# A change to a kernel

A Trainium2 kernel in raw Bass. Each change is traced through the code before it is run; then its result is given, and at the end why.

## The inputs

From the reference program:

~~~python
kernel_name = 'mk_conv_preact_d2_conv_nchw16_35c695'
~~~

The reference program's inputs, by name, type and shape:

~~~text
x: float32 [8, 16, 512, 512]
L0_conv_w_fft_real: float32 [16, 16, 3, 3, 3]
L0_conv_w_fft_imag: float32 [16, 16, 3, 3, 3]
L0_conv_rot_w: float32 [3, 16]
L0_conv_rot_b: float32 [3]
L0_conv_bn_gamma: float32 [3]
L0_conv_bn_beta: float32 [3]
L1_conv_weight: float32 [16, 16, 3, 3]
~~~

## The kernel

This version passes the check below. Parts that the changes do not touch are left out, as marked.

~~~python
from contextlib import ExitStack
import concourse.bass as bass
from concourse import mybir
F32 = mybir.dt.float32
F16 = mybir.dt.float16
BF16 = mybir.dt.bfloat16
I32 = mybir.dt.int32
ALU = mybir.AluOpType
ACT = mybir.ActivationFunctionType
AX = mybir.AxisListType
B, C, H, W = 8, 16, 512, 512
P = 128
NPIX = H * W
GROUP = 2
K3 = 27
PITCH = W // 2 + 1
TROWS = H // 4 + 1
FOUT = TROWS * PITCH
FIN = (TROWS + 1) * PITCH + 1
BANK = 512
CB = 2
CH = CB * BANK
NFULL = FOUT // CH
NCH = NFULL + 1
TAIL = FOUT - NFULL * CH
EDGE = TAIL + PITCH + 2
ROWS_CH = 4
ALL = B * NCH
PASSES = [(whl, xhl, dj) for whl, xhl in ((0, 0), (1, 0), (0, 1)) for dj in range(2)]
NX = 4
NO = 3
AHEAD = 4
LAG = NCH + 2
RING = NCH + 4
RCOLS = RING * CH
NXT = PITCH + 3
SLOTS = 4
TRAIL = 2
GN_EPS, BN_EPS = 1e-5, 1e-5
YS = 16.0
WS = 64.0
X1S = YS * WS
HS = 4.0
VALID = NPIX // 8
PXP = NPIX // P
ACHUNK = 2048
NACH = PXP * C // ACHUNK
ASLOTS = 8
AROUND = 4
ABLK = ACHUNK // P
AS = 2.0 ** -8
_COLS = [("gm", 128), ("id0", 256), ("id1", 256), ("pmask", 2), ("row0", 1), ("rown", 1)]
_FIRST = [("mask_g", 128), ("fold", 16), ("rep", 128), ("pair", 16), ("id16", 16),
          ("ones", 128), ("u", 9), ("v", 9), ("cm", 4), ("sm", 3), ("image", 8)]
def places(table):
    at, found = 0, {}
    for name, width in table:
        found[name] = (at, at + width)
        at += width
    return found, at
COL, NCONST = places(_COLS)
FCOL, NFIRST = places(_FIRST)
JOBS = []
JOB0, JOB1 = {}, {}
for _g in range(ALL + LAG):
    if _g < ALL:
        JOB0[_g] = len(JOBS)
        JOBS.append((0, _g))
    if _g >= LAG:
        JOB1[_g - LAG] = len(JOBS)
        JOBS.append((1, _g - LAG))
def l1_chunk(h):
    k = h % NCH
    return NFULL if k == 0 else k - 1
def conv_program(nc, x_pix, x_tiles, wf, rotw, small, w1band, consts, firsts, out):
    ctx = ExitStack()
    with ctx:
        def sb(name, shape, dt=F32):
            return ctx.enter_context(nc.sbuf_tensor(name, shape, dt))
        def sem(name):
            return ctx.enter_context(nc.semaphore(name))
        big = sb("x1", [P, RCOLS])
        x1 = big[:, :].bitcast(F16).rearrange("p (f n) -> p f n", f=2)
        nat = sb("nat", [P, 2, NX * CH + NXT], F16)
        xin = sb("xin", [P, NX, CH])
        outb = sb("outb", [P, NO, CH])
        wc0 = sb("wc0", [P, 2, 2, 2, 2, 64], F16)
        wc1 = sb("wc1", [P, 2, 2, 2, 2, 64], F16)
        cst = sb("cst", [P, NCONST])
        w32 = sb("w32", [P, 256])
        w132 = sb("w132", [P, 256])
        wtmp = sb("wtmp", [P, 256])
        wtmp1 = sb("wtmp1", [P, 256])
        id1s = sb("id1s", [P, 256])
        stats = sb("stats", [P, (CB * NFULL + 1) * 6])
        gnp = sb("gnp", [P, 6, B])
        sm = sb("sm", [P, 40])
        bias = sb("bias", [P, 4])
        chl = sb("chl", [P, 2], F16)
        smallp = sb("smallp", [P, 9])
        rw = sb("rw", [C, 3])
        ps = ctx.enter_context(nc.psum_tensor("ps", [P, 8, BANK], F32))
        psf = ps[:, :, :].rearrange("p a b -> p (a b)")
        taps = nc.dram_tensor("taps_scratch", [B, C, 5, 5, C], F32).ap()
        at_ = [0]
        def early(width, parts=P):
            a = at_[0]
            at_[0] = a + width
            return big[0:parts, a:a + width]
        apix = early(ASLOTS * ACHUNK).rearrange("p (s n) -> p s n", s=ASLOTS)
# ... lines 111 to 115 left out
        TAPS_AT = at_[0]
        early(at_[0] % 2)
        alo = early(AROUND * ACHUNK // 2).bitcast(BF16).rearrange("p (s k c) -> p s k c", s=AROUND, k=ABLK)
        ahi = early(AROUND * ABLK * (P + 2) // 2).bitcast(F16).rearrange("p (s k c) -> p s k c", s=AROUND, k=ABLK)
# ... lines 120 to 123 left out
        zc = early(384)
        assert at_[0] <= RCOLS
        TAPS_SLOT = min((TAPS_AT - 256) // (CH // 2), RING - 1)
        def c(name, parts=P):
            if name in COL:
                a, z = COL[name]
                return cst[0:parts, a:z]
            a, z = FCOL[name]
            return first[0:parts, a:z]
# ... lines 133 to 146 left out
        w_in = sem("w_in")
        pad_done = sem("pad_done")
        hi0_ready = sem("hi0_ready")
        lo0_ready = sem("lo0_ready")
        w0_ready = sem("w0_ready")
        lower_done = sem("lower_done")
        pe_done = sem("pe_done")
        summed = sem("summed")
        hi1_ready = sem("hi1_ready")
        lo1_done = sem("lo1_done")
        wrapped = sem("wrapped")
        st_in = sem("st_in")
        st_pe = sem("st_pe")
        st_read = sem("st_read")
        l1_ready = sem("l1_ready")
        bias_ready = sem("bias_ready")
        o_done = sem("o_done")
        out_done = [sem(f"out_done{s}") for s in range(NO)]
        dve_step = sem("dve_step")
        pool_step = sem("pool_step")
        passed = sem("passed")
        def hold(eng, signal, value):
            eng.wait_ge(signal, value)
            eng.sem_inc(passed, 1)
        block = ctx.enter_context(nc.Block())
        def taps_out(eng, b, signal):
            for row in range(3):
                eng.dma_start(taps[b, :, 1 + row, 1:4, :].rearrange("c q o -> q c o"),
                              tapsb[9 * b + 3 * row:9 * b + 3 * row + 3, :].rearrange("q (c o) -> q c o", c=C)
                              ).then_inc(signal, 16)
        def reads(n):
            return CH if n < NFULL else TAIL + 1
        def writes(n):
            return CH if n < NFULL else TAIL
        def banks_of(n):
            return (reads(n) + BANK - 1) // BANK
        def psum_of(job, width):
            at_ = (job % SLOTS) * CH
            return psf[:, at_:at_ + width]
        def x1_slot(g):
            return (g % RING) * CH
        @block.sync
        def _(sp):
            for dst, src in ((cst[:, :], consts), (first, firsts), (rw[:, :], rotw), (smallp[:, :], small),
                             (wfs, wf), (w132[:, :], w1band)):
                sp.dma_start(dst, src).then_inc(const_in, 16)
            with sp.Fori(0, B) as b:
                with sp.Fori(0, NACH // ASLOTS) as jj:
                    for s in range(ASLOTS):
                        k = b * NACH + jj * ASLOTS + s
                        hold(sp, a_lo, k + 1)
                        sp.dma_start(apix[:, s, :], x_pix[b, :, bass.ds((jj * ASLOTS + s) * ACHUNK, ACHUNK)]
                                     ).then_inc(a_in[s], 16)
            def load_x(g):
                b, n = divmod(g, NCH)
                if g >= NX:
                    sp.wait_ge(lo0_ready, g - NX + 1)
                sp.dma_start(xin[:, g % NX, 0:writes(n)], x_tiles[b, :, n * CH:n * CH + writes(n)]
                             ).then_inc(x_in[g % NX], 16)
            for g in range(NX):
                load_x(g)
            hold(sp, zve, Z_ZPAD)
            sp.dma_start(taps.rearrange("b c p q o -> (b c) (p q o)"), zpad).then_inc(zdma, 16)
            hold(sp, zdma, 16)
            hold(sp, zve, Z_TAPS)
            def load_weights(b):
                for half in range(2):
                    for r in range(2):
                        for ci in range(2):
                            g = ((half * 2 + r) * 2 + ci) * C
                            for rows, m in (((r, 4), 0),) if half == 0 else (((2 + r, 2), 0), ((r, 2), 128)):
                                sp.dma_start(w32[g:g + C, m:m + 64 * rows[1]].rearrange("c (a m) -> c a m", m=64),
                                             taps[b, :, rows[0]:rows[0] + rows[1], ci:ci + 4, :].rearrange(
                                                 "c a q o -> c a (q o)")).then_inc(w_in, 16)
            taps_out(sp, 0, zdma)
            hold(sp, zdma, 16 * 4)
            load_weights(0)
            def store(h):
                b, n = h // NCH, l1_chunk(h)
                sp.wait_ge(o_done, h + 1)
                sp.dma_start(out[b, :, n * CH:n * CH + writes(n)], outb[:, h % NO, 0:writes(n)]
                             ).then_inc(out_done[h % NO], 16)
            for g in range(NX, 2 * NX):
                load_x(g)
            for g in range(ALL + LAG):
                b, n = divmod(g, NCH)
                if g + 2 * NX < ALL:
                    load_x(g + 2 * NX)
                if n == 8 and b < B - 1:
                    sp.wait_ge(w0_ready, b + 1)
                    sp.wait_ge(taps_rest, 16 * 3 * (B - 1))
                    load_weights(b + 1)
                if g >= LAG:
                    store(g - LAG)
            for s in range(NO):
                sp.wait_ge(out_done[s], 16 * ((ALL - s + NO - 1) // NO))
        @block.tensor
        def _(pe):
            pe.sem_inc(a_gram, AROUND)
            pe.wait_ge(a_zero, 1)
            with pe.Fori(0, B // 2) as bb:
                for h in range(2):
# ... lines 249 to 263 left out
                    mm.then_inc(zpe, 1)
            def mm(out_, lhs, rhs, last=True):
                m = nc.tensor.matmul(out_, lhs, rhs, start=True, stop=True)
                if last:
                    m.then_inc(zpe, 1)
# ... lines 269 to 286 left out
            mm(ps[:, 7, 16:24], c("ones", C), zc[0:C, 368:376])
            def quarter(layer, i, n, job, k, half, kind, q, first, last):
                whl, xhl, dj = PASSES[k]
                rows = slice(64 * half, 64 * half + 64)
                w = min(BANK, reads(n) - q * BANK)
                off = q * BANK + dj + (PITCH if half != kind and kind else 0)
                bank = CB * (job % SLOTS) + q
                lhs = (wc0 if layer == 0 else wc1)[rows, (i // NCH) % 2, whl, kind, dj, :]
                if layer == 0:
                    a = (i % NX) * CH + off
                    return nc.tensor.matmul(ps[64 * kind:64 * kind + 64, bank, 0:w], lhs, nat[rows, xhl, a:a + w],
                                            start=first, stop=last)
                a = x1_slot((i // NCH) * NCH + n) + off
                done = 0
                while done < w:
                    z = (a + done) % RCOLS
                    part = min(w - done, RCOLS - z)
                    ins = nc.tensor.matmul(ps[64 * kind:64 * kind + 64, bank, done:done + part], lhs,
                                           x1[rows, xhl, z:z + part], start=first and done == 0, stop=last and done + part == w)
                    done += part
                return ins
            def chunk_of(job):
                layer, i = JOBS[job]
                return i % NCH if layer == 0 else l1_chunk(i)
            def ready(job):
                layer, i = JOBS[job]
                b, k = divmod(i, NCH)
                if layer == 0:
                    pe.wait_ge(lo0_ready, i + 1 if k == NFULL else i + 2)
                    if k == 0:
                        pe.wait_ge(w0_ready, b + 1)
                elif k == 0:
                    pe.wait_ge(wrapped, b + 1)
                    pe.wait_ge(l1_ready, b + 1)
                if job >= SLOTS:
                    layer, i = JOBS[job - SLOTS]
                    if layer == 0:
                        pe.wait_ge(lo1_done, i + 1)
                        if i % NCH == NFULL:
                            pe.wait_ge(st_read, i // NCH + 1)
                    else:
                        pe.wait_ge(o_done, i + 1)
            pe.wait_ge(zve, Z_S)
            banks = [(job, q) for job in range(len(JOBS)) for q in range(banks_of(chunk_of(job)))]
            means = {JOB0[b * NCH + NFULL] + 3: b for b in range(B)}
            for at_ in range(len(banks) + TRAIL):
                if at_ < len(banks):
                    job, q = banks[at_]
                    if q == 0:
                        ready(job)
                    if q == banks_of(chunk_of(job)) - 1 and job in means:
                        b = means[job]
                        pe.wait_ge(st_in, b + 1)
                        nc.tensor.matmul(ps[:, CB * ((job - 3) % SLOTS) + 1, 0:2], c("gm"), sm[:, 12:14],
                                         start=True, stop=True).then_inc(st_pe, 1)
                if at_ >= TRAIL:
                    pe.wait_ge(lower_done, at_ - TRAIL + 1)
                for k in range(len(PASSES)):
                    if at_ < len(banks):
                        layer, i = JOBS[job]
                        for kind in range(2):
                            done = quarter(layer, i, chunk_of(job), job, k, 0, kind, q, k == 0, False)
                        if k == len(PASSES) - 1:
                            done.then_inc(lower_done, 1)
                    if at_ >= TRAIL:
                        job1, q1 = banks[at_ - TRAIL]
                        layer1, i1 = JOBS[job1]
                        for kind in range(2):
                            done = quarter(layer1, i1, chunk_of(job1), job1, k, 1, kind, q1, False,
                                           k == len(PASSES) - 1)
                        if k == len(PASSES) - 1 and q1 == banks_of(chunk_of(job1)) - 1:
                            done.then_inc(pe_done, 1)
        @block.scalar
        def _(act):
            with act.Fori(0, B) as b:
                with act.Fori(0, NACH // ASLOTS) as jj:
                    for s in range(ASLOTS):
                        act.wait_ge(a_in[s], 16 * (b * (NACH // ASLOTS) + jj + 1))
                        act.wait_ge(a_gram, b * NACH + jj * ASLOTS + s + 1)
                        nc.scalar.activation(ahi[:, s % AROUND, :, 0:P], apix[:, s, :].rearrange("p (k c) -> p k c", c=P),
                                             ACT.Identity, scale=AS).then_inc(a_hi, 1)
            act.wait_ge(zve, Z_VAR)
            nc.scalar.activation(zc[0:C, 48:64], zc[0:C, 32:48], ACT.Sqrt).then_inc(zac, 1)
            act.wait_ge(zve, Z_BNVAR)
            nc.scalar.activation(zc[:, 176:179], zc[:, 172:175], ACT.Sqrt).then_inc(zac, 1)
            act.wait_ge(zve, Z_ANGLE)
            nc.scalar.activation(zc[:, 232:240], zc[:, 224:232], ACT.Tanh).then_inc(zac, 1)
            act.wait_ge(zve, Z_COSARG)
            nc.scalar.activation(zc[:, 248:256], zc[:, 240:248], ACT.Sin).then_inc(zac, 1)
            act.wait_ge(zve, Z_PHASE)
            nc.scalar.activation(zc[:, 272:288], zc[:, 256:272], ACT.Sin).then_inc(zac, 1)
            def hi0(g):
                b, n = divmod(g, NCH)
                w = CH if n < NFULL else EDGE
                act.wait_ge(pad_done, g + 1)
                if g >= NX:
                    act.wait_ge(pe_done, JOB0[g - NX] + 1)
                nc.scalar.activation(nat[:, 0, (g % NX) * CH:(g % NX) * CH + w], xin[:, g % NX, 0:w], ACT.Identity,
                                     scale=gnp[:, 1, b:b + 1]).then_inc(hi0_ready, 1)
            def hi1(g):
                b, n = divmod(g, NCH)
                at_ = x1_slot(g)
                if g == TAPS_SLOT:
                    act.wait_ge(taps_rest, 16 * 3 * (B - 1))
                act.wait_ge(summed, g + 1)
                nc.scalar.activation(x1[:, 0, at_:at_ + writes(n)], psum_of(JOB0[g], writes(n)), ACT.Identity,
                                     scale=gnp[:, 5, b:b + 1]).then_inc(hi1_ready, 1)
            def finish(h):
                b, n = h // NCH, l1_chunk(h)
                if h % NCH == 0:
                    act.wait_ge(bias_ready, b + 1)
                if h >= NO:
                    act.wait_ge(out_done[h % NO], 16 * (h // NO))
                act.wait_ge(pe_done, JOB1[h] + 1)
                nc.scalar.activation(outb[:, h % NO, 0:writes(n)], psum_of(JOB1[h], writes(n)), ACT.Identity,
                                     bias=bias[:, b % 2:b % 2 + 1], scale=1.0 / (HS * X1S)).then_inc(o_done, 1)
            act.wait_ge(zve, Z_S)
            for g in range(NX):
                hi0(g)
            for g in range(ALL + LAG):
                if g + NX < ALL:
                    hi0(g + NX)
                if g < ALL:
                    hi1(g)
                if g >= LAG:
                    finish(g - LAG)
        @block.gpsimd
        def _(pool):
            G = nc.gpsimd
            steps = [0]
            def link(ins):
                ins.then_inc(pool_step, 1)
                steps[0] += 1
                pool.wait_ge(pool_step, steps[0])
            def meet(views):
                for a, z in views:
                    last = G.tensor_tensor(z, a, z, ALU.add)
                link(last)
                for a, z in views:
                    last = G.tensor_copy(a, z)
                link(last)
            def column_ends(b, lo, hi):
                base = b * NCH * CH
                t = lo
                while t < hi:
                    lap = [(base + t * PITCH + s) // RCOLS for s in (0, PITCH - 1)]
                    z = t + 1
                    while z < hi and [(base + z * PITCH + s) // RCOLS for s in (0, PITCH - 1)] == lap:
                        z += 1
                    a, e = [(base + t * PITCH + s) % RCOLS for s in (0, PITCH - 1)]
                    span = (z - t - 1) * PITCH + 1
                    meet([(x1[:, part, a:a + span:PITCH], x1[:, part, e:e + span:PITCH]) for part in range(2)])
                    t = z
            def row_ends(b):
                base = b * NCH * CH
                done = 0
                while done < PITCH:
                    a, z = ((base + t * PITCH + done) % RCOLS for t in (0, TROWS - 1))
                    w = min(PITCH - done, RCOLS - a, RCOLS - z)
                    meet([(x1[:, part, a:a + w], x1[:, part, z:z + w]) for part in range(2)])
                    done += w
            pool.wait_ge(zve, Z_TAPS)
            pool.wait_ge(zdma, 16)
            for b in range(1, B):
                taps_out(pool, b, taps_rest)
            for b in range(B):
                rows = 0
                for n in (7, 15, 23, NFULL - 1, NFULL):
                    pool.wait_ge(lo1_done, b * NCH + n + 1)
                    upto = TROWS if n == NFULL else (n + 1) * CH // PITCH
                    column_ends(b, rows, upto)
                    rows = upto
                row_ends(b)
                pool.sem_inc(wrapped, 1)
        @block.vector
        def _(ve):
            V = nc.vector
            ve.sem_inc(a_lo, ASLOTS)
            ve.sem_inc(a_mask, 2)
            V.memset(ahi[:, :, :, P:P + 1], 1.0)
            V.memset(zerof, 0.0).then_inc(a_zero, 1)
            ve.wait_ge(const_in, 16 * 6)
            with ve.Fori(0, B // 2) as bb:
                for h in range(2):
                    b = bb * 2 + h
                    with ve.Fori(0, NACH // ASLOTS) as jj:
                        for s in range(ASLOTS):
                            ve.wait_ge(a_hi, b * NACH + jj * ASLOTS + s + 1)
                            V.scalar_tensor_tensor(alo[:, s % AROUND, :, :], apix[:, s, :].rearrange("p (k c) -> p k c", c=P),
                                                   AS, ahi[:, s % AROUND, :, 0:P], ALU.mult, ALU.subtract).then_inc(a_lo, 1)
                    ve.wait_ge(zpe, b + 1)
                    V.tensor_copy(gtmp, ps[:, h, 0:P]).then_inc(a_part, 1)
                    V.tensor_copy(gcol[:, 0:1], ps[:, h, P:P + 1]).then_inc(a_part, 1)
                    ve.wait_ge(a_part, 3 * b + 2)
                    V.scalar_tensor_tensor(gtmp, ps[:, 2 + h, 0:P], 2.0, gtmp, ALU.mult, ALU.add).then_inc(a_part, 1)
                    V.tensor_tensor(colsum[:, bass.ds(b, 1)], ps[:, 2 + h, P:P + 1], gcol[:, 0:1], ALU.add)
                    hold(ve, a_part, 3 * b + 3)
                    V.tensor_tensor(gmask[:, bass.ds(b, 1), :].rearrange("p b q -> p (b q)"), gtmp,
                                    c("mask_g"), ALU.mult).then_inc(a_mask, 1)
            count = [0]
            def link(ins):
                count[0] += 1
                ins.then_inc(zve, 1)
                ve.wait_ge(zve, count[0])
                return count[0]
            pe_steps = [B]
            act_steps = [0]
            def after_pe():
                pe_steps[0] += 1
                ve.wait_ge(zpe, pe_steps[0])
            def after_act():
                act_steps[0] += 1
                ve.wait_ge(zac, act_steps[0])
            def at(k, n):
                assert k == n, (k, n)
            link(V.memset(zpad, 0.0))
            ve.wait_ge(a_mask, B + 2)
            at(link(V.tensor_scalar(colsum, colsum, 1.0 / (AS * NPIX), None, ALU.mult)), Z_SUMS)
            after_pe()
# ... lines 506 to 511 left out
            diag = wtmp[0:C, 0:B * C].rearrange("p (b c) -> p b c", b=B)
            link(V.tensor_tensor(diag, gram, c("id16", C).unsqueeze(1).to_broadcast([C, B, C]), ALU.mult))
            n = link(V.tensor_reduce(zc[0:C, 8:16], diag, AX.X, ALU.add))
            at(n, Z_MOM)
# ... lines 516 to 524 left out
            def newton(inv, std, var, tmp):
                link(V.reciprocal(inv, std))
                link(V.tensor_tensor(tmp, inv, inv, ALU.mult))
                link(V.tensor_tensor(tmp, tmp, var, ALU.mult))
                link(V.tensor_scalar(tmp, tmp, -0.5, 1.5, ALU.mult, ALU.add))
                link(V.tensor_tensor(inv, inv, tmp, ALU.mult))
# ... lines 531 to 553 left out
            def bo(a):
                return a.rearrange("p (b o) -> p b o", o=3)
            def ob(a):
                return a.rearrange("p (b o) -> p o b", o=3)
# ... lines 558 to 609 left out
            def by_image(a):
                return a.unsqueeze(2).to_broadcast([n2, B, 9])
            def by_tap(a):
                return a.unsqueeze(1).to_broadcast([n2, B, 9])
# ... lines 614 to 628 left out
            def post(ins):
                ins.then_inc(dve_step, 1)
                steps[0] += 1
                return steps[0]
            def after(step):
                ve.wait_ge(dve_step, step)
            def pad(g):
                b, n = divmod(g, NCH)
                mean = gnp[:, 0, b:b + 1]
                slot = xin[:, g % NX, :]
                ve.wait_ge(x_in[g % NX], 16 * (g // NX + 1))
                if n == 0:
                    V.tensor_copy(slot[:, 0:PITCH], mean.to_broadcast([P, PITCH]))
                    lo, rows = PITCH, ROWS_CH - 1
                elif n == NFULL:
                    V.tensor_copy(slot[:, TAIL:EDGE], mean.to_broadcast([P, EDGE - TAIL]))
                    lo, rows = TAIL - PITCH, 1
                else:
                    lo, rows = ROWS_CH * n, ROWS_CH
                V.tensor_copy(slot[:, lo:lo + (rows - 1) * PITCH + 1:PITCH], mean.to_broadcast([P, rows])
                              ).then_inc(pad_done, 1)
            def lo0(g):
                b, n = divmod(g, NCH)
                w = CH if n < NFULL else EDGE
                a = (g % NX) * CH
                ve.wait_ge(hi0_ready, g + 1)
                ins = V.scalar_tensor_tensor(nat[:, 1, a:a + w], xin[:, g % NX, 0:w], gnp[:, 1, b:b + 1],
                                             nat[:, 0, a:a + w], ALU.mult, ALU.subtract)
                if g % NX == 0:
                    after(post(ins))
                    ins = V.tensor_copy(nat[:, :, NX * CH:NX * CH + NXT], nat[:, :, 0:NXT])
                ins.then_inc(lo0_ready, 1)
            def lo1(g):
                b, n = divmod(g, NCH)
                at_ = x1_slot(g)
                ve.wait_ge(hi1_ready, g + 1)
                V.scalar_tensor_tensor(x1[:, 1, at_:at_ + writes(n)], psum_of(JOB0[g], writes(n)), gnp[:, 5, b:b + 1],
                                       x1[:, 0, at_:at_ + writes(n)], ALU.mult, ALU.subtract).then_inc(lo1_done, 1)
            def by_columns(job, lo, rows):
                pairs = bass.AP(tensor=psf.tensor, offset=(job % SLOTS) * CH + lo, ap=[psf.ap[0], [PITCH, rows], [1, 2]])
                return post(V.tensor_tensor(pairs, pairs, c("pmask").unsqueeze(1).to_broadcast([P, rows, 2]), ALU.mult))
            def one_column(job, at_, side):
                one = psum_of(job, CH)[:, at_:at_ + 1]
                return post(V.tensor_tensor(one, one, c("pmask")[:, side:side + 1], ALU.mult))
            def mask(g):
                n, job = g % NCH, JOB0[g]
                ve.wait_ge(pe_done, job + 1)
                if n == 0:
                    row = psum_of(job, CH)[:, 0:PITCH]
                    after(post(V.tensor_scalar(row, row, c("row0"), None, ALU.mult)))
                    one_column(job, 0, 1)
                    return by_columns(job, PITCH - 1, ROWS_CH - 1)
                if n == NFULL:
                    row = psum_of(job, CH)[:, TAIL - PITCH:TAIL]
                    after(post(V.tensor_scalar(row, row, c("rown"), None, ALU.mult)))
                    one_column(job, TAIL - 1, 0)
                    return by_columns(job, TAIL - PITCH - 1, 1)
                return by_columns(job, ROWS_CH * n - 1, ROWS_CH)
            def sums(g):
                n = g % NCH
                acc = psum_of(JOB0[g], CH)
                for k in range((writes(n) + BANK - 1) // BANK):
                    at_ = (n * CB + k) * 6
                    ins = V.bn_stats(stats[:, at_:at_ + 6], acc[:, k * BANK:min((k + 1) * BANK, writes(n))])
                return ins.then_inc(summed, 1)
            def high(dst, src, kind):
                return V.tensor_copy(dst[:, 0, kind].rearrange("p d (a m) -> p a d m", a=2),
                                     src[:, 128 * kind:128 * kind + 128].rearrange("p (a d m) -> p a d m", a=2, d=2))
            def low(dst, src, kind):
                hi, lo = [dst[:, part, kind].rearrange("p d (a m) -> p a d m", a=2) for part in range(2)]
                return V.tensor_tensor(lo, src[:, 128 * kind:128 * kind + 128].rearrange(
                    "p (a d m) -> p a d m", a=2, d=2), hi, ALU.subtract)
            def weights0(b, part):
                if part == 0:
                    ve.wait_ge(w_in, 16 * 12 * (b + 1))
                    after(post(V.tensor_scalar(wtmp[:, :], w32[:, :], gnp[:, 3, b:b + 1], None, ALU.mult)))
                elif part == 1:
                    after(post(V.scalar_tensor_tensor(wtmp[:, :], c("id0"), gnp[:, 2, b:b + 1], wtmp[:, :],
                                                      ALU.mult, ALU.add)))
                elif part == 2:
                    high(wc0[:, b % 2], wtmp, 0)
                    after(post(high(wc0[:, b % 2], wtmp, 1)))
                else:
                    low(wc0[:, b % 2], wtmp, 0)
                    low(wc0[:, b % 2], wtmp, 1).then_inc(w0_ready, 1)
            s1 = {name: sm[:, k:k + 1] for k, name in enumerate(
                ("A1", "V1", "A2", "V2", "E1", "E2", "fA", "fE", "kp", "d", "u", "spare", "A", "Q", "M", "neg", "v", "half",
                 "y", "h", "cc", "alpha"))}
            seed = sm[:, 24:25].bitcast(I32)
            y0 = sm[:, 24:25]
            def most_sums():
                return post(V.bn_aggr(sm[:, 0:2], stats[:, 0:CB * NFULL * 6]))
            def moments(b):
                k1 = post(V.bn_aggr(sm[:, 2:4], stats[:, CB * NFULL * 6:]))
                post(V.tensor_scalar(s1["d"], gnp[:, 0, b:b + 1], -X1S, s1["kp"], ALU.mult, ALU.add))
                k2 = post(V.tensor_scalar(s1["E1"], s1["A1"], s1["A1"], s1["V1"], ALU.mult, ALU.add))
                after(k1)
                k3 = post(V.tensor_scalar(s1["fA"], s1["A2"], TAIL / VALID, s1["A1"], ALU.mult, ALU.add))
                k4 = post(V.tensor_scalar(s1["E2"], s1["A2"], s1["A2"], s1["V2"], ALU.mult, ALU.add))
                after(k3)
                k5 = post(V.tensor_scalar(s1["A"], s1["fA"], s1["d"], None, ALU.subtract))
                after(k4)
                k6 = post(V.tensor_scalar(s1["fE"], s1["E2"], TAIL / VALID, s1["E1"], ALU.mult, ALU.add))
                after(k5)
                k7 = post(V.tensor_scalar(s1["u"], s1["fA"], s1["A"], s1["d"], ALU.add, ALU.mult))
                after(k7)
                V.tensor_scalar(s1["Q"], s1["fE"], s1["u"], None, ALU.subtract).then_inc(st_in, 1)
            def spread(b):
                got = ps[:, CB * (JOB0[b * NCH + NFULL] % SLOTS) + 1, 0:2]
                ve.wait_ge(st_pe, b + 1)
                after(post(V.tensor_copy(s1["M"], got[:, 0:1])))
                V.tensor_scalar(s1["neg"], s1["M"], s1["M"], got[:, 1:2], ALU.mult, ALU.subtract).then_inc(st_read, 1)
                ve.wait_ge(st_read, b + 1)
                k1 = post(V.tensor_scalar(s1["v"], s1["neg"], -1.0, GN_EPS * X1S * X1S, ALU.mult, ALU.add))
                post(V.tensor_scalar(s1["half"], s1["neg"], 0.5, -0.5 * GN_EPS * X1S * X1S, ALU.mult, ALU.add))
                k2 = post(V.tensor_scalar(bias[:, 2 + b % 2:3 + b % 2], s1["M"], 1.0 / X1S, None, ALU.mult))
                after(k1)
                k3 = post(V.tensor_scalar(seed, s1["v"].bitcast(I32), 1, None, ALU.arith_shift_right))
                k4 = post(V.tensor_scalar(s1["cc"], s1["d"], s1["M"], gnp[:, 5, b:b + 1], ALU.add, ALU.mult))
                after(k3)
                k5 = post(V.tensor_scalar(s1["y"].bitcast(I32), seed, -1.0, float(0x5f3759df), ALU.mult, ALU.add))
                after(k4)
                k6 = post(V.tensor_copy(chl[:, 0:1], s1["cc"]))
                after(k6)
                k7 = post(V.tensor_tensor(chl[:, 1:2], s1["cc"], chl[:, 0:1], ALU.subtract))
                after(k7)
                for turn in range(3):
                    after(post(V.tensor_scalar(s1["h"], s1["y"], s1["half"], s1["y"], ALU.mult, ALU.mult)))
                    after(post(V.tensor_scalar(s1["y"], s1["h"], 1.5, s1["y"], ALU.add, ALU.mult)))
                after(post(V.tensor_scalar(s1["alpha"], s1["y"], X1S, gnp[:, 4, b:b + 1], ALU.mult, ALU.mult)))
            def weights1(b):
                at_ = x1_slot(b * NCH + NFULL)
                for part in range(2):
                    V.tensor_copy(x1[:, part, at_ + TAIL:at_ + EDGE], chl[:, part:part + 1].to_broadcast([P, EDGE - TAIL]))
                after(post(V.scalar_tensor_tensor(wtmp1[:, :], w132[:, :], s1["alpha"], id1s[:, :], ALU.mult, ALU.add)))
                high(wc1[:, b % 2], wtmp1, 0)
                after(post(high(wc1[:, b % 2], wtmp1, 1)))
                low(wc1[:, b % 2], wtmp1, 0)
                low(wc1[:, b % 2], wtmp1, 1).then_inc(l1_ready, 1)
            def biased(b):
                h = b * NCH
                ve.wait_ge(pe_done, JOB1[h] + 1)
                V.tensor_scalar(bias[:, b % 2:b % 2 + 1], psum_of(JOB1[h], CH)[:, TAIL:TAIL + 1], -1.0 / (HS * X1S),
                                bias[:, 2 + b % 2:3 + b % 2], ALU.mult, ALU.add).then_inc(bias_ready, 1)
            for g in range(NX):
                pad(g)
            for part in range(4):
                weights0(0, part)
            for g in range(NX):
                lo0(g)
            pad(NX)
            for g in range(ALL + LAG):
                b, n = divmod(g, NCH)
                if g > LAG and (g - LAG - 1) % NCH == 0:
                    biased((g - LAG - 1) // NCH)
                if g >= ALL:
                    continue
                masked = mask(g)
                if n == NFULL:
                    post(V.tensor_copy(s1["kp"], psum_of(JOB0[g], CH)[:, TAIL:TAIL + 1]))
                elif g + NX + 1 < ALL:
                    pad(g + NX + 1)
                after(masked)
                sums(g)
                if n == NFULL:
                    ve.wait_ge(summed, g + 1)
                    moments(b)
                    lo1(g)
                    if g + NX + 1 < ALL:
                        pad(g + NX + 1)
                    if b == 0:
                        lo0(g + NX)
                    spread(b)
                    weights1(b)
                    if b > 0 and g + NX < ALL:
                        lo0(g + NX)
                else:
                    if g + NX < ALL:
                        lo0(g + NX)
                    lo1(g)
                if n == NFULL - 1:
                    after(most_sums())
                if n == 2:
                    after(post(V.tensor_scalar(id1s[:, :], c("id1"), gnp[:, 4, b:b + 1], None, ALU.mult)))
                if b < B - 1 and 14 <= n < 18:
                    weights0(b + 1, n - 14)
Z_ZPAD = 1
Z_SUMS = 2
Z_MOM = Z_SUMS + 4 + 2
Z_VAR = Z_MOM + 5
Z_WA = Z_VAR + 5 + 4 + 3
Z_FORMS = Z_WA + 1 + 6 + 1
Z_BNVAR = Z_FORMS + 2 + 2 + 3 + 2 + 3 + 2 + 2
Z_ANGLE = Z_BNVAR + 5 + 1 + 3 + 1
Z_COSARG = Z_ANGLE + 1
Z_PHASE = Z_COSARG + 2
Z_T = Z_PHASE + 10 + 6 + 3
Z_TAPS = Z_T + 1
Z_MOST = Z_TAPS + 1
Z_BOUND = Z_MOST + 1
Z_S = Z_BOUND + 3
def row_first(band):
    import numpy as np
    return np.ascontiguousarray(band.reshape(P, 2, 2, 2, 32).transpose(0, 1, 3, 2, 4)).reshape(P, 256)
def constants():
# ... lines 834 to 836 left out
    def put(name, a):
        to, (lo, hi) = (k, COL[name]) if name in COL else (early, FCOL[name])
        a = np.asarray(a, np.float32)
        to[0:a.shape[0], lo:hi] = a.reshape(a.shape[0], hi - lo)
    p = np.arange(P)
    ch = p % C
    put("mask_g", (p[:, None] // C) == (p[None, :] // C))
    put("fold", ch[:, None] == np.arange(C)[None, :])
    put("gm", (ch[:, None] // GROUP == ch[None, :] // GROUP) / (8 * GROUP))
    put("rep", np.arange(C)[:, None] == ch[None, :])
    c16 = np.arange(C)
    put("pair", (c16[:, None] // GROUP == c16[None, :] // GROUP) / GROUP)
    put("id16", np.eye(C))
    put("ones", np.ones((P, P)))
    half, r, ci = p // 64, p // 32 % 2, p // 16 % 2
    id0, id1 = np.zeros((P, 2, 2, 64)), np.zeros((P, 2, 2, 64))
    for kind in range(2):
        rows0 = 2 * (half if kind == 0 else 1 - half) + r
        rows1 = 2 * (half if kind == 0 else 1 - half) + 1 - r
        for dj in range(2):
            for m in range(64):
# ... lines 858 to 873 left out
    put("cm", np.tile(np.abs(fs)[:, None] == np.arange(4), (2, 1)))
    put("sm", np.tile((np.abs(fs)[:, None] == np.arange(1, 4)) * np.sign(fs)[:, None], (2, 1)))
# ... lines 876 to 890 left out
    for half in range(2):
# ... lines 892 to 905 left out
def kernel(x, L0_conv_w_fft_real, L0_conv_w_fft_imag, L0_conv_rot_w, L0_conv_rot_b, L0_conv_bn_gamma,
# ... lines 907 to 913 left out
    args = [nc.dram_tensor(name, a.shape, F32, kind="ExternalInput").ap() for name, a in arrays.items()]
    out = nc.dram_tensor("out", (B, P, FOUT), F32, kind="ExternalOutput").ap()
    conv_program(nc, *args, out)
    got = run_bass_kernel_spmd(nc, [arrays], core_ids=[0]).results[0]["out"]
    got = got.reshape(B, 4, 2, C, TROWS, PITCH)[..., :PITCH - 1].transpose(0, 3, 4, 1, 5, 2)
    return np.ascontiguousarray(got.reshape(B, C, 4 * TROWS, W)[:, :, 2:2 + H, :])
~~~

## The check

Each version is built for the chip and then run in the instruction-level simulator with its race detector on. The run must end, and the outputs must be finite and agree with the reference within bounds. A version can fail by a data race, a semaphore race, a deadlock, NaN or inf, wrong values, a read of memory that it has not written, or a refusal by the build. The simulator fills memory that was never written with NaN and refuses most reads of bytes that still belong to an earlier tile.

## Change 1, to the kernel above

~~~diff
--- before.py
+++ after.py
@@ -42,6 +42,9 @@
 X1S = YS * WS
 HS = 4.0
 VALID = NPIX // 8
+PARTS = [(0, 10), (10, 20), (20, NFULL - 1)]
+PART_AT = CB * (NFULL - 1) * 6
+STATS = PART_AT + 3 * len(PARTS) + (CB + 1) * 6
 PXP = NPIX // P
 ACHUNK = 2048
 NACH = PXP * C // ACHUNK
@@ -92,7 +95,7 @@
         wtmp = sb("wtmp", [P, 256])
         wtmp1 = sb("wtmp1", [P, 256])
         id1s = sb("id1s", [P, 256])
-        stats = sb("stats", [P, (CB * NFULL + 1) * 6])
+        stats = sb("stats", [P, STATS])
         gnp = sb("gnp", [P, 6, B])
         sm = sb("sm", [P, 40])
         bias = sb("bias", [P, 4])
@@ -159,6 +162,8 @@
         st_pe = sem("st_pe")
         st_read = sem("st_read")
         l1_ready = sem("l1_ready")
+        seeded = sem("seeded")
+        alpha_ready = sem("alpha_ready")
         bias_ready = sem("bias_ready")
         o_done = sem("o_done")
         out_done = [sem(f"out_done{s}") for s in range(NO)]
@@ -169,6 +174,9 @@
             eng.wait_ge(signal, value)
             eng.sem_inc(passed, 1)
         block = ctx.enter_context(nc.Block())
+        stat = {name: sm[:, k:k + 1] for k, name in enumerate(
+            ("A1", "V1", "fA", "E1", "kp", "d", "u", "spare", "A", "Q", "M", "neg", "v", "half", "seed", "y", "h", "cc",
+             "alpha"))}
         def taps_out(eng, b, signal):
             for row in range(3):
                 eng.dma_start(taps[b, :, 1 + row, 1:4, :].rearrange("c q o -> q c o"),
@@ -337,7 +345,7 @@
                     if q == banks_of(chunk_of(job)) - 1 and job in means:
                         b = means[job]
                         pe.wait_ge(st_in, b + 1)
-                        nc.tensor.matmul(ps[:, CB * ((job - 3) % SLOTS) + 1, 0:2], c("gm"), sm[:, 12:14],
+                        nc.tensor.matmul(ps[:, CB * ((job - 3) % SLOTS) + 1, 0:2], c("gm"), sm[:, 8:10],
                                          start=True, stop=True).then_inc(st_pe, 1)
                 if at_ >= TRAIL:
                     pe.wait_ge(lower_done, at_ - TRAIL + 1)
@@ -457,7 +465,20 @@
                     column_ends(b, rows, upto)
                     rows = upto
                 row_ends(b)
-                pool.sem_inc(wrapped, 1)
+                pool.wait_ge(seeded, b + 1)
+                for turn in range(3):
+                    link(G.tensor_scalar(stat["h"], stat["y"], stat["half"], stat["y"], ALU.mult, ALU.mult))
+                    link(G.tensor_scalar(stat["y"], stat["h"], 1.5, stat["y"], ALU.add, ALU.mult))
+                G.tensor_scalar(stat["alpha"], stat["y"], X1S, gnp[:, 4, b:b + 1], ALU.mult, ALU.mult
+                                ).then_inc(alpha_ready, 1)
+                link(G.tensor_scalar(stat["cc"], stat["d"], stat["M"], gnp[:, 5, b:b + 1], ALU.add, ALU.mult))
+                link(G.tensor_copy(chl[:, 0:1], stat["cc"]))
+                link(G.tensor_tensor(chl[:, 1:2], stat["cc"], chl[:, 0:1], ALU.subtract))
+                at_ = x1_slot(b * NCH + NFULL)
+                for part in range(2):
+                    last = G.tensor_copy(x1[:, part, at_ + TAIL:at_ + EDGE],
+                                         chl[:, part:part + 1].to_broadcast([P, EDGE - TAIL]))
+                last.then_inc(wrapped, 1)
         @block.vector
         def _(ve):
             V = nc.vector
@@ -688,7 +709,7 @@
                 n = g % NCH
                 acc = psum_of(JOB0[g], CH)
                 for k in range((writes(n) + BANK - 1) // BANK):
-                    at_ = (n * CB + k) * 6
+                    at_ = (n * CB + k) * 6 + (3 * len(PARTS) if n >= NFULL - 1 else 0)
                     ins = V.bn_stats(stats[:, at_:at_ + 6], acc[:, k * BANK:min((k + 1) * BANK, writes(n))])
                 return ins.then_inc(summed, 1)
             def high(dst, src, kind):
@@ -711,56 +732,38 @@
                 else:
                     low(wc0[:, b % 2], wtmp, 0)
                     low(wc0[:, b % 2], wtmp, 1).then_inc(w0_ready, 1)
-            s1 = {name: sm[:, k:k + 1] for k, name in enumerate(
-                ("A1", "V1", "A2", "V2", "E1", "E2", "fA", "fE", "kp", "d", "u", "spare", "A", "Q", "M", "neg", "v", "half",
-                 "y", "h", "cc", "alpha"))}
-            seed = sm[:, 24:25].bitcast(I32)
-            y0 = sm[:, 24:25]
-            def most_sums():
-                return post(V.bn_aggr(sm[:, 0:2], stats[:, 0:CB * NFULL * 6]))
+            def part_sums(k):
+                lo, hi = PARTS[k]
+                triple = stats[:, PART_AT + 3 * k:PART_AT + 3 * k + 3]
+                after(post(V.bn_aggr(triple[:, 1:3], stats[:, CB * lo * 6:CB * hi * 6])))
+                return post(V.tensor_scalar(triple[:, 2:3], triple[:, 2:3], float(CH * (hi - lo)), None, ALU.mult))
             def moments(b):
-                k1 = post(V.bn_aggr(sm[:, 2:4], stats[:, CB * NFULL * 6:]))
-                post(V.tensor_scalar(s1["d"], gnp[:, 0, b:b + 1], -X1S, s1["kp"], ALU.mult, ALU.add))
-                k2 = post(V.tensor_scalar(s1["E1"], s1["A1"], s1["A1"], s1["V1"], ALU.mult, ALU.add))
-                after(k1)
-                k3 = post(V.tensor_scalar(s1["fA"], s1["A2"], TAIL / VALID, s1["A1"], ALU.mult, ALU.add))
-                k4 = post(V.tensor_scalar(s1["E2"], s1["A2"], s1["A2"], s1["V2"], ALU.mult, ALU.add))
-                after(k3)
-                k5 = post(V.tensor_scalar(s1["A"], s1["fA"], s1["d"], None, ALU.subtract))
+                post(V.tensor_scalar(stat["d"], gnp[:, 0, b:b + 1], -X1S, stat["kp"], ALU.mult, ALU.add))
+                after(post(V.bn_aggr(sm[:, 0:2], stats[:, PART_AT:])))
+                post(V.tensor_scalar(stat["E1"], stat["A1"], stat["A1"], stat["V1"], ALU.mult, ALU.add))
+                post(V.tensor_scalar(stat["fA"], stat["A1"], FOUT / VALID, None, ALU.mult))
+                k4 = post(V.tensor_scalar(stat["A"], stat["A1"], FOUT / VALID, stat["d"], ALU.mult, ALU.subtract))
                 after(k4)
-                k6 = post(V.tensor_scalar(s1["fE"], s1["E2"], TAIL / VALID, s1["E1"], ALU.mult, ALU.add))
+                k5 = post(V.tensor_scalar(stat["u"], stat["fA"], stat["A"], stat["d"], ALU.add, ALU.mult))
                 after(k5)
-                k7 = post(V.tensor_scalar(s1["u"], s1["fA"], s1["A"], s1["d"], ALU.add, ALU.mult))
-                after(k7)
-                V.tensor_scalar(s1["Q"], s1["fE"], s1["u"], None, ALU.subtract).then_inc(st_in, 1)
+                V.tensor_scalar(stat["Q"], stat["E1"], FOUT / VALID, stat["u"], ALU.mult, ALU.subtract).then_inc(st_in, 1)
             def spread(b):
                 got = ps[:, CB * (JOB0[b * NCH + NFULL] % SLOTS) + 1, 0:2]
                 ve.wait_ge(st_pe, b + 1)
-                after(post(V.tensor_copy(s1["M"], got[:, 0:1])))
-                V.tensor_scalar(s1["neg"], s1["M"], s1["M"], got[:, 1:2], ALU.mult, ALU.subtract).then_inc(st_read, 1)
+                after(post(V.tensor_copy(stat["M"], got[:, 0:1])))
+                V.tensor_scalar(stat["neg"], stat["M"], stat["M"], got[:, 1:2], ALU.mult, ALU.subtract).then_inc(st_read, 1)
                 ve.wait_ge(st_read, b + 1)
-                k1 = post(V.tensor_scalar(s1["v"], s1["neg"], -1.0, GN_EPS * X1S * X1S, ALU.mult, ALU.add))
-                post(V.tensor_scalar(s1["half"], s1["neg"], 0.5, -0.5 * GN_EPS * X1S * X1S, ALU.mult, ALU.add))
-                k2 = post(V.tensor_scalar(bias[:, 2 + b % 2:3 + b % 2], s1["M"], 1.0 / X1S, None, ALU.mult))
+                k1 = post(V.tensor_scalar(stat["v"], stat["neg"], -1.0, GN_EPS * X1S * X1S, ALU.mult, ALU.add))
+                post(V.tensor_scalar(bias[:, 2 + b % 2:3 + b % 2], stat["M"], 1.0 / X1S, None, ALU.mult))
                 after(k1)
-                k3 = post(V.tensor_scalar(seed, s1["v"].bitcast(I32), 1, None, ALU.arith_shift_right))
-                k4 = post(V.tensor_scalar(s1["cc"], s1["d"], s1["M"], gnp[:, 5, b:b + 1], ALU.add, ALU.mult))
-                after(k3)
-                k5 = post(V.tensor_scalar(s1["y"].bitcast(I32), seed, -1.0, float(0x5f3759df), ALU.mult, ALU.add))
-                after(k4)
-                k6 = post(V.tensor_copy(chl[:, 0:1], s1["cc"]))
-                after(k6)
-                k7 = post(V.tensor_tensor(chl[:, 1:2], s1["cc"], chl[:, 0:1], ALU.subtract))
-                after(k7)
-                for turn in range(3):
-                    after(post(V.tensor_scalar(s1["h"], s1["y"], s1["half"], s1["y"], ALU.mult, ALU.mult)))
-                    after(post(V.tensor_scalar(s1["y"], s1["h"], 1.5, s1["y"], ALU.add, ALU.mult)))
-                after(post(V.tensor_scalar(s1["alpha"], s1["y"], X1S, gnp[:, 4, b:b + 1], ALU.mult, ALU.mult)))
+                k2 = post(V.tensor_scalar(stat["seed"].bitcast(I32), stat["v"].bitcast(I32), 1, None, ALU.arith_shift_right))
+                post(V.tensor_scalar(stat["half"], stat["neg"], 0.5, -0.5 * GN_EPS * X1S * X1S, ALU.mult, ALU.add))
+                after(k2)
+                V.tensor_scalar(stat["y"].bitcast(I32), stat["seed"].bitcast(I32), -1.0, float(0x5f3759df), ALU.mult, ALU.add
+                                ).then_inc(seeded, 1)
             def weights1(b):
-                at_ = x1_slot(b * NCH + NFULL)
-                for part in range(2):
-                    V.tensor_copy(x1[:, part, at_ + TAIL:at_ + EDGE], chl[:, part:part + 1].to_broadcast([P, EDGE - TAIL]))
-                after(post(V.scalar_tensor_tensor(wtmp1[:, :], w132[:, :], s1["alpha"], id1s[:, :], ALU.mult, ALU.add)))
+                ve.wait_ge(alpha_ready, b + 1)
+                after(post(V.scalar_tensor_tensor(wtmp1[:, :], w132[:, :], stat["alpha"], id1s[:, :], ALU.mult, ALU.add)))
                 high(wc1[:, b % 2], wtmp1, 0)
                 after(post(high(wc1[:, b % 2], wtmp1, 1)))
                 low(wc1[:, b % 2], wtmp1, 0)
@@ -770,6 +773,9 @@
                 ve.wait_ge(pe_done, JOB1[h] + 1)
                 V.tensor_scalar(bias[:, b % 2:b % 2 + 1], psum_of(JOB1[h], CH)[:, TAIL:TAIL + 1], -1.0 / (HS * X1S),
                                 bias[:, 2 + b % 2:3 + b % 2], ALU.mult, ALU.add).then_inc(bias_ready, 1)
+            for k, (lo, hi) in enumerate(PARTS):
+                post(V.memset(stats[:, PART_AT + 3 * k:PART_AT + 3 * k + 1], float(CH * (hi - lo))))
+            after(steps[0])
             for g in range(NX):
                 pad(g)
             for part in range(4):
@@ -781,11 +787,13 @@
                 b, n = divmod(g, NCH)
                 if g > LAG and (g - LAG - 1) % NCH == 0:
                     biased((g - LAG - 1) // NCH)
+                if g == ALL:
+                    weights1(B - 1)
                 if g >= ALL:
                     continue
                 masked = mask(g)
                 if n == NFULL:
-                    post(V.tensor_copy(s1["kp"], psum_of(JOB0[g], CH)[:, TAIL:TAIL + 1]))
+                    post(V.tensor_copy(stat["kp"], psum_of(JOB0[g], CH)[:, TAIL:TAIL + 1]))
                 elif g + NX + 1 < ALL:
                     pad(g + NX + 1)
                 after(masked)
@@ -794,20 +802,20 @@
                     ve.wait_ge(summed, g + 1)
                     moments(b)
                     lo1(g)
+                    if g + NX < ALL:
+                        lo0(g + NX)
                     if g + NX + 1 < ALL:
                         pad(g + NX + 1)
-                    if b == 0:
-                        lo0(g + NX)
                     spread(b)
-                    weights1(b)
-                    if b > 0 and g + NX < ALL:
-                        lo0(g + NX)
                 else:
                     if g + NX < ALL:
                         lo0(g + NX)
                     lo1(g)
-                if n == NFULL - 1:
-                    after(most_sums())
+                    if n == 0 and b > 0:
+                        weights1(b - 1)
+                for k, (_, hi) in enumerate(PARTS):
+                    if n == hi:
+                        after(part_sums(k))
                 if n == 2:
                     after(post(V.tensor_scalar(id1s[:, :], c("id1"), gnp[:, 4, b:b + 1], None, ALU.mult)))
                 if b < B - 1 and 14 <= n < 18:
~~~

### Trace

1. The hunks, in order.
 - Constants: `PARTS`, `PART_AT`, `STATS`.
 - `stats` is resized.
 - New semaphores `seeded` and `alpha_ready`.
 - A table `stat` over columns of `sm` replaces `s1`, with new indices.
 - The PE means matmul reads `sm[:, 8:10]`.
 - Pool takes the Newton turns, `alpha`, `cc`, `chl` and the `x1` pad, and `wrapped` moves to the last copy.
 - `sums` offsets chunks from n = 31.
 - `part_sums` replaces `most_sums`; `moments`, `spread` and `weights1` are rewritten.
 - Three memsets write the part counts.
 - The loop calls `weights1` one chunk later, and `lo0` before `pad` and `spread`.

2. Sizes. PITCH = 257, TROWS = 129, FOUT = 33153, NFULL = 32, NCH = 33, TAIL = 385, EDGE = 644, VALID = 32768, LAG = 35, RING = 37, ALL = 264. `PARTS` = (0,10), (10,20), (20,31). `PART_AT` = 2·31·6 = 372 and `STATS` = 372 + 9 + 18 = 399. Growth is nine columns, 36 bytes per partition. The printed tensors add up as 151552 (x1) + 17424 (nat) + 16384 (xin) + 12288 (outb) + 4096 (wc0, wc1) + 2576 (cst) + 5120 (five of 256 columns) + 1596 (stats) + 420 (small ones) = 211456 bytes against about 212992. That fits unless the left-out lines allocate more; `first` and others appear there, and where they live is not printed.

3. Does every column of `stats[:, 372:399]` exist before its read at n = 32? Columns 372, 375, 378 come from the memsets, followed by `after(steps[0])`. Columns 373–374, 376–377, 379–380 come from `part_sums` at n = 10, 20, 31. Chunk n = 31 writes at 62·6 + 9 = 381 and 387; n = 32 writes 393..398 in one bank. All 27 are filled, with no overlap. Chunks 0..30 fill 0..371, and the parts read 0:120, 120:240, 240:372.

4. Are the `bn_stats` results complete when `part_sums` reads them? The call at n == hi follows `lo1(g)`, which waits `hi1_ready` g+1, and ScalarE waits `summed` g+1 before that. So sums through hi have completed. Inside, `after(post(V.bn_aggr(...)))` precedes the in-place multiply, and `after(part_sums(k))` closes it.

5. Arithmetic. A triple of count, mean and count·variance is formed: count 10240 or 11264, mean, and variance times count. The Trainium skill does not give the record layout of `bn_stats`. The old code aggregated a 385-wide tail, whose even and odd halves have counts 193 and 192, so records with counts were already in use. Combining 9 records gives mean A1 and variance V1 over FOUT. The old `fA` was A1 + A2·TAIL/VALID with A1 over 32768 = VALID elements, which is sum/VALID; the new A1·FOUT/VALID is the same. `E1`·FOUT/VALID matches the old `fE`, and `A`, `u`, `Q` keep their formulas.

6. Ordering in `moments`. `d` reads `kp`; the wait on `summed` g+1 is met by a later instruction of the same in-order Vector queue, so `kp` is written. `after(post(bn_aggr))` covers `d` as well, since `dve_step` counts both. `after(k4)` covers `E1`, `fA`, `A`; `after(k5)` covers `u`. `Q` increments `st_in`. Columns: A = 8, Q = 9, which is `sm[:, 8:10]`; `A1`, `V1` = 0, 1, matching `sm[:, 0:2]`.

7. Does Pool see finished `y`, `half`, `M`, `d`? `seeded` rides on the write of `y`. `half` is posted just before it, outside `after(k2)`. The PSUM page states that VectorE queues are strict FIFO, and `y` follows `half`. The passing `w0_ready` uses that relation too: one increment on the second `low` vouches for both to PE. `M` was followed by `after`, and `d` by several.

8. Pool's chain: each turn links `h` then `y`; `alpha` reads a linked `y`; `cc` is linked, `chl[:, 0:1]` linked, `chl[:, 1:2]` linked. All operands are SBUF per-partition columns, so no PSUM touches Pool. Each Q7 core owns its 16 partitions, and these operations stay within a partition. With half = −0.5v, h = y·half·y and y = (h + 1.5)·y is the old step. The two pad copies precede `wrapped` through the second; a core works through its share in order, so all cores finishing the second includes the first.

9. Could Vector overwrite `d`, `M`, `y` or `half` for image b+1 while Pool still reads them for b? `alpha_ready` fires before `cc` reads `d` and `M`, so it does not protect them. Following the other path: `wrapped` b+1 comes after the chain; PE waits it before JOB1[33b], placed after JOB0[33(b+1)+2]. Vector's `moments(b+1)` at chunk 33(b+1)+32 waits `pe_done` of that chunk's job, much later in PE order. The `wrapped` wait therefore orders the rewrite. The same path covers `chl`, and `alpha` for b+1 needs `seeded` b+2, posted after `weights1(b)` has completed under `after`.

10. The `x1` pad. For b = 0 Pool writes slot 32, columns 385..643 of it, after `lo1_done` 33. The slot's previous user g−37 is read by layer 1 up to JOB1[g−36], which PE puts before JOB0[g]; `lo1_done` g+1 follows from that job's `pe_done`. The reader, chunk 32 of layer 1, comes after PE's wait on `wrapped`. Row and column meets stay below TAIL. For the reused early memory, ScalarE's `taps_rest` wait at `TAPS_SLOT` precedes any later-slot write; the exact place of `tapsb` is in left-out lines.

11. Deadlock check around `weights1`. At g = 33 Vector waits `alpha_ready` 1; Pool needs `lo1_done` 33 and `seeded` 1, both issued at g = 32. PE needs `l1_ready` 1 only at JOB1[0], after JOB0[35]. Vector at g = 33 waits only for `pe_done` of JOB0[33]; its trailing two banks belong to job 34. In the middle, g = 66: the trailing banks lie in JOB1[31], not a k = 0 job, so no wait on `l1_ready` 2 intervenes. Last: `weights1(7)` runs at g = 264, and `biased(7)` at g = 267, after it. The cycle does not exist.

12. `lo0` before `spread` for every image. At g = 65, `lo0(69)` needs `hi0(69)`, which needs `pad(69)`, done at g = 64, and `pe_done` of JOB0[65], already waited by `mask`. ScalarE reaches it after `finish(29)`, whose job 94 precedes job 95. At g = 32, PE's means matmul in job 35 needs `lo0_ready` 37, supplied by `lo0(36)` before `spread(0)`. At g = 263 the call is skipped. `pad` after `lo0` touches a different `xin` slot.

13. Late `weights1` and its inputs. `id1s` is rewritten at n == 2, while `weights1(b−1)` runs at n == 0 and waits for its read, so image b−1's value is used. `wc1[:, b % 2]` was last used by image b−2, whose final JOB1 precedes JOB0[33b+2] in PE order, already done at g = 33(b+1). `wtmp1` has no other printed user.

14. Weighing. No fault was found. The riskiest new access is Vector's rewrite of `d` and `M` against Pool's `cc`, closed by PE's `wrapped` wait followed by Vector's `pe_done` wait. The residual risk is the 27-column `bn_aggr` with hand-made records and Pool's mixed-dtype operands, on which the Trainium skill does not rule. The forecast is a pass.

Verdict before the run: it passes the check (chance of passing: 82 in 100).

### Result

The version passed the check. It also gave the right result on a Trainium2 chip.

## Why change 1 passed

A near version failed with a data race:

~~~text
RaceCondition: Single-core race (core 0)
READ(sm) without proper synchronization with prior op WRITE(sm) which is DVE instruction #501, but this READ is only synchronized with DVE instructions through #500.
Prior Instruction I-32528 : DVE TensorScalarPtr out=[dt.float32@sm_set+5:[[40, 128], [1, 1]]] in=[dt.float32@gnp_set:[[48, 128], [1, 1]], -1024, dt.float32@sm_set+4:[[40, 128], [1, 1]]] op0=AluOpType.mult reverse0=False op1=AluOpType.add reverse1=False apply_transpose=False is_tensor_scalar_addr=False is_scalar_tensor_tensor=False is_tensor_tensor_scan=False negate_second_output=False  update:S[dve_step]++1
[cut]
~~~

From that version to this one:

~~~diff
--- before.py
+++ after.py
@@ -739,9 +739,8 @@
                 return post(V.tensor_scalar(triple[:, 2:3], triple[:, 2:3], float(CH * (hi - lo)), None, ALU.mult))
             def moments(b):
-                k1 = post(V.bn_aggr(sm[:, 0:2], stats[:, PART_AT:]))
-                k2 = post(V.tensor_scalar(stat["d"], gnp[:, 0, b:b + 1], -X1S, stat["kp"], ALU.mult, ALU.add))
-                after(k1)
+                post(V.tensor_scalar(stat["d"], gnp[:, 0, b:b + 1], -X1S, stat["kp"], ALU.mult, ALU.add))
+                after(post(V.bn_aggr(sm[:, 0:2], stats[:, PART_AT:])))
                 post(V.tensor_scalar(stat["E1"], stat["A1"], stat["A1"], stat["V1"], ALU.mult, ALU.add))
-                k3 = post(V.tensor_scalar(stat["fA"], stat["A1"], FOUT / VALID, None, ALU.mult))
+                post(V.tensor_scalar(stat["fA"], stat["A1"], FOUT / VALID, None, ALU.mult))
                 k4 = post(V.tensor_scalar(stat["A"], stat["A1"], FOUT / VALID, stat["d"], ALU.mult, ALU.subtract))
                 after(k4)
~~~

The easiest place to break was `d` inside `moments`. Vector writes `stat["d"]`, and a few instructions later `k4` reads it to form `A`. The Vector page says the drain does not make a same-engine read after a write safe, and that AWS's compiler treats such a read as needing a semaphore; the check's race detector asked for a wait here.

This version posts `d` first and then runs `after(post(V.bn_aggr(sm[:, 0:2], stats[:, PART_AT:])))`. Both increment `dve_step`, so waiting for the later count covers `d` as well as the aggregate.

The near version posted `bn_aggr` as `k1`, then `d` as `k2`, and waited only `after(k1)`; `k2` was never waited for ahead of `A`. Its message fits: the unsynchronized write is the TensorScalarPtr to `sm_set+5`, which is column 5 of `stat`, `d`, computed with -1024 = `-X1S` from `kp` in column 4. That write is #501, while the read is covered only through #500, which is likely the `bn_aggr`. The reader is cut from the message; likely it is the `A` instruction, the first to use `stat["d"]`.

Across engines, Pool's late read of `d` and `M` for `cc` is ordered before Vector's next rewrite by PE's `wrapped` wait and then `pe_done`.

The trace in hindsight. Step 6 decided it: it notes that "`after(post(bn_aggr))` covers `d` as well, since `dve_step` counts both", which is exactly what the near version lacked. Step 14 ranked the cross-image rewrite of `d` and `M` as riskiest; the near run failed nearer, within `moments`.



The result settles the doubts of steps 5 and 14: the hand-made three-column records and Pool's mixed-dtype operands build and give right values, on the chip as well. It also settles the space sum of step 2. Steps 2 and 10 touched left-out lines for `first` and `tapsb` and said so. Step 7 leaned on FIFO order and on the `w0_ready` pattern.

To carry over. When same-engine instructions are reordered around a counted wait, check for each later read that its producer is posted at or before the count waited for; a producer posted after that point is not covered.
